# A change to a kernel

A Trainium2 kernel in raw Bass. Each change is traced through the code before it is run; then its result is given, and at the end why.

## The inputs

From the reference program:

~~~python
kernel_name = 'mk_xattn_ffn_d1_seqx_r4_0668e9'
~~~

The reference program's inputs, by name, type and shape:

~~~text
x: float32 [2, 1024, 256]
ctx_768: float32 [2, 77, 192]
L0_xattn_Wq: float32 [256, 512]
L0_xattn_Wk: float32 [192, 512]
L0_xattn_Wv: float32 [192, 512]
L0_xattn_Wo: float32 [512, 256]
L0_xattn_bo: float32 [256]
L0_ffn_w_gate: float32 [1024, 256]
L0_ffn_w_up: float32 [1024, 256]
L0_ffn_w_down: float32 [256, 1024]
~~~

## The kernel

This version passes the check below. Parts that the changes do not touch are left out, as marked.

~~~python
from contextlib import ExitStack
import concourse.bass as bass
from concourse import mybir
F32 = mybir.dt.float32
F32R = mybir.dt.float32r
F16 = mybir.dt.float16
BF16 = mybir.dt.bfloat16
ALU = mybir.AluOpType
ACT = mybir.ActivationFunctionType
AX_X = mybir.AxisListType.X
P = 128
B, S, D = 2, 1024, 256
CTX, DC = 77, 192
H, DH = 8, 64
INNER = H * DH
FF = 1024
PER_BATCH = S // P
TILES = B * PER_BATCH
KD = D // P
KC = 2
PC = DC // KC
HC = INNER // P
ROWS = H * CTX
HALF = ROWS // 2
PT = 5
PAD = PT * P
KF = FF // P
HF = FF // 2
LN_EPS = 1e-5
Q_EPS = 1e-5
SCALE = DH ** -0.5
QMAX = 127.0
F16_ZERO = 1536.0
MAGIC = float(2 ** 23 + 0x6600)
ROUND = float(3 * 2 ** 22)
XG = 4
NG = TILES // XG
WCH = 6
WC = 1024
WARM_UP = 9
def build(nc, x, ctx_t, wq_t, wk, wv, wo, bo, wg_t, wu_t, wd_t, out):
    with ExitStack() as stack:
        def sb(name, shape, dt=F32):
            return stack.enter_context(nc.sbuf_tensor(name, shape, dt))
        def sem(name):
            return stack.enter_context(nc.semaphore(name))
        x_sb = sb("x_sb", [P, TILES, D])
        xc_sb = sb("xc_sb", [P, TILES, D])
        ctx_sb = sb("ctx_sb", [PC, KC, B * CTX])
        wq_sb = sb("wq_sb", [P, HC, D])
        wk_sb = sb("wk_sb", [PC, KC, INNER])
        wv_sb = sb("wv_sb", [PC, KC, INNER])
        wo_sb = sb("wo_sb", [P, HC, D])
        bo_sb = sb("bo_sb", [1, D])
        w_sb = sb("w_sb", [P, WCH, WC])
        w_q = sb("w_q", [P, WCH, WC], BF16)
        ident = sb("ident", [P, P])
        ident16 = sb("ident16", [P, P], F16)
        ones = sb("ones", [P, P])
        bias_row = sb("bias_row", [1, P])
        minus_half = sb("minus_half", [P, TILES])
        kv_t = sb("kv_t", [P, HC, B * CTX])
        v_diag = sb("v_diag", [P, B, HC, 2 * P])
        a_hi = sb("a_hi", [P, B, KD, ROWS], F32R)
        a_lo = sb("a_lo", [P, B, KD, ROWS], F32R)
        bw_hi = sb("bw_hi", [P, B, PT, D], F32R)
        bw_lo = sb("bw_lo", [P, B, PT, D], F32R)
        xn_sb = sb("xn_sb", [P, 2, D])
        xt_hi = sb("xt_hi", [P, 2, KD, P], F32R)
# ... lines 70 to 89 left out
        w_gain = sb("w_gain", [P, 1])
        w_tmp = sb("w_tmp", [P, 2])
        x_amax = sb("x_amax", [P, TILES])
        x_step = sb("x_step", [P, TILES])
        x_inv = sb("x_inv", [P, TILES])
        x_mul = sb("x_mul", [P, TILES])
        x_step2 = sb("x_step2", [P, TILES])
        h_unit = sb("h_unit", [P, TILES])
        x_rounded = sb("x_rounded", [P, 2, D])
        xq_t = sb("xq_t", [P, 2, KD, P], BF16)
        g_relu = sb("g_relu", [P, 2, HF])
        g_sq = sb("g_sq", [P, 2, HF])
        h_sb = sb("h_sb", [P, 2, FF])
        h_least = sb("h_least", [P, TILES])
        h_unit_down = sb("h_unit_down", [P, TILES])
        h_amax = sb("h_amax", [P, 2])
        h_step = sb("h_step", [P, 2])
        h_mul = sb("h_mul", [P, 2])
        y_unit = sb("y_unit", [P, TILES])
        h_rounded = sb("h_rounded", [P, 2, FF])
        hq_t = sb("hq_t", [P, 2, KF, P], BF16)
        bank = [stack.enter_context(nc.psum_tensor(f"bank{n}", [P, 512], F32)) for n in range(8)]
        xt_ps = bank[6][:, 0:KD * P].rearrange("p (k q) -> p k q", k=KD)
        pt_ps = (bank[4][:, 0:3 * P], bank[5][:, 0:2 * P])
        PT_CUT = (slice(0, 3), slice(3, PT))
        ht_ps = [bank[4 + u][:, :].bitcast(F16) for u in range(2)]
        xq_ps = bank[6][:, 0:P].bitcast(F16)
        x_in = [sem(f"x_in{g}") for g in range(NG)]
        kq_in, vo_in, w_in = sem("kq_in"), sem("vo_in"), [sem(f"w_in{n}") for n in range(3)]
        ident_set, consts_set = sem("ident_set"), sem("consts_set")
        k_done, k_copied = sem("k_done"), sem("k_copied")
        v_done, v_copied, v_zeroed = sem("v_done"), sem("v_copied"), sem("v_zeroed")
        a_done, a_hi_done, a_lo_done = sem("a_done"), sem("a_hi_done"), sem("a_lo_done")
        bw_done, bw_hi_done, bw_lo_done = sem("bw_done"), sem("bw_hi_done"), sem("bw_lo_done")
        stats_done, mv_done, ve_done = sem("stats_done"), sem("mv_done"), sem("ve_done")
        rstd_done, xn_done = sem("rstd_done"), sem("xn_done")
        w_abs_done, w_sum_done, w_scaled = sem("w_abs_done"), sem("w_sum_done"), sem("w_scaled")
        w_consts = sem("w_consts")
        w_rounded, w_clipped, w_quantised = sem("w_rounded"), sem("w_clipped"), sem("w_quantised")
        pool_waited, dve_waited = sem("pool_waited"), sem("dve_waited")
        xt_done, xt_hi_done, xt_lo_done = sem("xt_done"), sem("xt_hi_done"), sem("xt_lo_done")
        scores_done, max_done, exp_done = sem("scores_done"), sem("max_done"), sem("exp_done")
        inv_done, probs_done = sem("inv_done"), sem("probs_done")
        pt_done, pt_hi_done, pt_lo_done = sem("pt_done"), sem("pt_hi_done"), sem("pt_lo_done")
        attn_done, x1_done = sem("attn_done"), sem("x1_done")
        stats2_done, ve2_done = sem("stats2_done"), sem("ve2_done")
        agg2_done, rstd2_done = sem("agg2_done"), sem("rstd2_done")
        xc_done, xamax_done = sem("xc_done"), sem("xamax_done")
        xcoef, least_done = sem("xcoef"), sem("least_done")
        xr_done, xqt_done, xqt_copied = sem("xr_done"), sem("xqt_done"), sem("xqt_copied")
        gate_up_done = sem("gate_up_done")
        relu_done, square_done, h_done = sem("relu_done"), sem("square_done"), sem("h_done")
        hamax_done, hstep_done, hmul_done = sem("hamax_done"), sem("hstep_done"), sem("hmul_done")
        yunit_done = sem("yunit_done")
        hr_done, ht_done, ht_copied = sem("hr_done"), sem("ht_done"), sem("ht_copied")
        down_done, y_done, stored = sem("down_done"), sem("y_done"), sem("stored")
        block = stack.enter_context(nc.Block())
        x_view = x.rearrange("b (p i) d -> p i b d", p=P)
        out_view = out.rearrange("b (p i) d -> p i b d", p=P)
        IG = XG // B
        def a_place(g):
            c, n = divmod(g, 4)
            first = n % 2 + 4 * (n // 2)
            return c, bank[g], slice(first, first + 3, 2)
        AG = 4 * KD
        def v_place(c):
            return bank[4 + c // 2][:, (c % 2) * B * CTX:(c % 2 + 1) * B * CTX]
        BW_GROUPS = [(b, kt, min(2, PT - kt), bank[(7, 4, 5)[kt // 2]]) for b in range(B) for kt in range(0, PT, 2)]
        BG = len(BW_GROUPS) // B
        def after(t, n):
            return not isinstance(t, int) or t >= n
        def inside(t):
            return not isinstance(t, int) or 0 <= t < TILES
        @block.sync
        def _(sp):
            def load_x(g):
                for b in range(B):
                    sp.dma_start(x_sb[:, g * XG + b:(g + 1) * XG:B, :],
                                 x_view[:, g * IG:(g + 1) * IG, b, :]).then_inc(x_in[g], 16)
            sp.dma_start(wk_sb[:, :, :], wk.rearrange("(c p) n -> p c n", p=PC)).then_inc(kq_in, 16)
            sp.dma_start(wq_sb[:, :, :], wq_t.rearrange("(c p) n -> p c n", p=P)).then_inc(kq_in, 16)
            load_x(0)
            load_x(1)
            for n, w in enumerate((wg_t, wu_t, wd_t)):
                sp.dma_start(w_sb[:, 2 * n:2 * n + 2, :].rearrange("p c n -> p (c n)").rearrange(
                    "p (k m) -> p k m", m=w.shape[1]), w.rearrange("(k p) m -> p k m", p=P)).then_inc(w_in[n], 16)
            load_x(2)
            load_x(3)
            with sp.Fori(0, PER_BATCH) as i:
                sp.wait_ge(y_done, i * B + B)
                for b in range(B):
                    sp.dma_start(out_view[:, bass.ds(i, 1), b, :],
                                 x_sb[:, bass.ds(i * B + b, 1), :]).then_inc(stored, 16)
            sp.wait_ge(stored, 16 * TILES)
        @block.gpsimd
        def _(pool):
            pool.memset(ident[:, :], 0.0).then_inc(ident_set, 1)
            pool.memset(ident16[:, :], 0.0).then_inc(ident_set, 1)
            pool.wait_ge(ident_set, 2)
            for m in (ident, ident16):
                pool.affine_select(out=m[:, :], in_=m[:, :], compare_op=ALU.not_equal, fill=1.0, base=0,
                                   pattern=[[-1, P]], channel_multiplier=1).then_inc(ident_set, 1)
            pool.memset(minus_half[:, :], -0.5).then_inc(consts_set, 1)
            pool.memset(probs[:, :, ROWS:PAD], 0.0).then_inc(consts_set, 1)
            pool.memset(bias_row[:, :], 0.0).then_inc(consts_set, 1)
            pool.memset(ones[:, :], 1.0).then_inc(consts_set, 1)
            pool.memset(v_diag[:, :, :, :], 0.0).then_inc(v_zeroed, 1)
            pool.wait_ge(consts_set, 4)
            pool.memset(probs[:, :, ROWS:ROWS + 1], 1.0).then_inc(consts_set, 1)
            pool.memset(bias_row[:, ROWS % P:ROWS % P + 1], 1.0).then_inc(consts_set, 1)
            def invert_std(g):
                tiles = slice(g * XG, (g + 1) * XG)
                pool.wait_ge(ve_done, g + 1)
                pool.tensor_tensor(rstd[:, tiles], var_eps[:, tiles], minus_half[:, tiles],
                                   ALU.pow).then_inc(rstd_done, 1)
            def normalise(t, u):
                pool.wait_ge(inv_done, t + 1)
                if after(t, 2):
                    pool.wait_ge(pt_done, 2 * t - 2)
                pool.tensor_tensor(probs[:, u, 0:ROWS].rearrange("p (h j) -> p h j", h=H),
                                   expd[:, u, :].rearrange("p (h j) -> p h j", h=H),
                                   inv_sum[:, u, :].unsqueeze(2).to_broadcast([P, H, CTX]),
                                   ALU.mult).then_inc(probs_done, 1)
            def centre(t, u):
                one = bass.ds(t, 1)
                pool.wait_ge(agg2_done, t + 1)
                pool.sem_inc(pool_waited, 1)
                pool.tensor_tensor(xc_sb[:, one, :], x_sb[:, one, :],
                                   mv2[:, u, 0:1].unsqueeze(1).to_broadcast([P, 1, D]),
                                   ALU.subtract).then_inc(xc_done, 1)
            def invert_std2(half):
                tiles = slice(half * PER_BATCH, (half + 1) * PER_BATCH)
                pool.wait_ge(ve2_done, (half + 1) * PER_BATCH)
                pool.tensor_tensor(rstd2[:, tiles], var_eps2[:, tiles], minus_half[:, tiles],
                                   ALU.pow).then_inc(rstd2_done, 1)
            for g in range(2):
                invert_std(g)
            normalise(0, 0)
            for g in range(2, NG):
                invert_std(g)
            normalise(1, 1)
            with pool.Fori(1, PER_BATCH - 1) as pair:
                t = 2 * pair
                for u in range(2):
                    normalise(t + u, u)
                    centre(t + u - 2, u)
            invert_std2(0)
            for t in range(TILES - 2, TILES + 2):
                if t < TILES:
                    normalise(t, t % 2)
                centre(t - 2, t % 2)
            invert_std2(1)
            def round_h(t, u):
                pool.wait_ge(hmul_done, t + 1)
                if after(t, 2):
                    pool.wait_ge(ht_done, t - 1)
                pool.sem_inc(pool_waited, 1)
                pool.tensor_scalar(h_rounded[:, u, :], h_sb[:, u, :], h_mul[:, u:u + 1], MAGIC, ALU.mult,
                                   ALU.add).then_inc(hr_done, 1)
            round_h(0, 0)
            round_h(1, 1)
            with pool.Fori(1, PER_BATCH) as pair:
                round_h(2 * pair, 0)
                round_h(2 * pair + 1, 1)
        @block.scalar
        def _(act):
            act.dma_start(ctx_sb[:, :, :], ctx_t.rearrange("(c p) n -> p c n", p=PC)).then_inc(kq_in, 16)
            act.dma_start(wv_sb[:, :, :], wv.rearrange("(c p) n -> p c n", p=PC)).then_inc(vo_in, 16)
            act.dma_start(wo_sb[:, :, :], wo.rearrange("(c p) n -> p c n", p=P)).then_inc(vo_in, 16)
            act.dma_start(bo_sb[:, :], bo.rearrange("(a n) -> a n", a=1)).then_inc(vo_in, 16)
            def split_xt(t, u):
                act.wait_ge(xt_done, t + 1)
                act.activation(xt_hi[:, u, :, :], xt_ps, ACT.Copy).then_inc(xt_hi_done, 1)
            def split_pt(t):
                for n in range(2):
                    act.wait_ge(pt_done, 2 * t + n + 1)
                    act.activation(pt_hi[:, PT_CUT[n], :], pt_ps[n].rearrange("p (k q) -> p k q", q=P),
                                   ACT.Copy).then_inc(pt_hi_done, 1)
            def exps(t, u, part):
                if part == 0:
                    act.wait_ge(max_done, t + 1)
                    if after(t, 2):
                        act.wait_ge(probs_done, t - 1)
                for h in range(part * H // 2, (part + 1) * H // 2):
                    ps = bank[2 * u + h // (H // 2)]
                    col = (h % (H // 2)) * CTX
                    last = act.activation(expd[:, u, h * CTX:(h + 1) * CTX], ps[:, col:col + CTX], ACT.Exp,
                                          bias=neg_max[:, u, h:h + 1], accum_out=exp_sum[:, u, h:h + 1])
                if part == 1:
                    last.then_inc(exp_done, 1)
            def split_bw(b):
                for n in range(b * BG, (b + 1) * BG):
                    _, kt, count, ps = BW_GROUPS[n]
                    act.wait_ge(bw_done, n + 1)
                    act.activation(bw_hi[:, b, kt:kt + count, :],
                                   ps[:, 0:count * D].rearrange("p (k d) -> p k d", k=count),
                                   ACT.Copy).then_inc(bw_hi_done, 1)
            def sum_w(n):
                act.wait_ge(w_in[n], 16)
                if n:
                    act.wait_ge(w_abs_done, n)
                act.activation(w_abs[:, :], w_sb[:, 2 * n:2 * n + 2, :].rearrange("p c n -> p (c n)"),
                               ACT.Abs, accum_out=w_sum[:, n:n + 1]).then_inc(w_abs_done, 1)
            def round_w(n):
                act.activation(w_sb[:, bass.ds(n, 1), :], w_sb[:, bass.ds(n, 1), :], ACT.Identity,
                               bias=w_tmp[:, 1:2], scale=w_scale[:, bass.ds(n, 1)]).then_inc(w_rounded, 1)
            def step(t, u):
                split_pt(t)
                if inside(t + 2):
                    exps(t + 2, u, 0)
                if inside(t + 4):
                    split_xt(t + 4, u)
                if inside(t + 2):
                    exps(t + 2, u, 1)
            act.wait_ge(k_done, 1)
            act.activation(kv_t[:, 0:3, :], bank[6][:, 0:3 * B * CTX].rearrange("p (c n) -> p c n", c=3),
                           ACT.Copy).then_inc(k_copied, 1)
            act.activation(kv_t[:, 3, :], bank[7][:, 0:B * CTX], ACT.Copy).then_inc(k_copied, 1)
            for g in range(AG):
                c, ps, heads = a_place(g)
                act.wait_ge(a_done, g + 1)
                act.activation(a_hi[:, :, c, :].rearrange("p b (h j) -> p h b j", h=H)[:, heads],
                               ps[:, 0:2 * B * CTX].rearrange("p (h b j) -> p h b j", h=2, b=B),
                               ACT.Copy, scale=SCALE).then_inc(a_hi_done, 1)
            split_xt(0, 0)
            act.wait_ge(v_done, 1)
            act.wait_ge(v_zeroed, 1)
            for c in range(2):
                for e in range(2):
                    col = (2 * CTX - P) * c + e * CTX
                    act.activation(v_diag[e * DH:(e + 1) * DH, :, c, col:col + CTX],
                                   v_place(c)[e * DH:(e + 1) * DH, :].rearrange("p (b j) -> p b j", b=B),
                                   ACT.Copy).then_inc(v_copied, 1)
            split_xt(1, 1)
            sum_w(0)
# ... lines 325 to 342 left out
            def gate_relu(t, f):
                act.wait_ge(gate_up_done, 2 * t + f + 1)
                if after(t, 1):
                    act.wait_ge(square_done, 2 * t + f - 1)
                act.activation(g_relu[:, f, :], bank[2 * f][:, :], ACT.Relu).then_inc(relu_done, 1)
            def gate_square(t, f):
                act.wait_ge(relu_done, 2 * t + f + 1)
                if after(t, 1):
                    act.wait_ge(h_done, 2 * t + f - 1)
                act.activation(g_sq[:, f, :], g_relu[:, f, :], ACT.Square).then_inc(square_done, 1)
            def copy_ht(t, u):
                act.wait_ge(ht_done, t + 1)
                if after(t, 2):
                    act.wait_ge(down_done, t - 1)
                act.activation(hq_t[:, u, :, :].rearrange("p k q -> p (k q)"), ht_ps[u], ACT.Copy,
                               bias=-F16_ZERO).then_inc(ht_copied, 1)
            def copy_xqt(t, u):
                act.wait_ge(xqt_done, t + 1)
                if after(t, 2):
                    act.wait_ge(gate_up_done, 2 * t - 2)
                act.activation(xq_t[:, u, :, :].rearrange("p k q -> p (k q)"), xq_ps, ACT.Copy,
                               bias=-F16_ZERO).then_inc(xqt_copied, 1)
            def ff_step(t, u):
                if inside(t + 2):
                    gate_relu(t + 2, 0)
                if inside(t + 2):
                    gate_square(t + 2, 0)
                if inside(t + 3):
                    copy_xqt(t + 3, 1 - u)
                if inside(t + 2):
                    gate_relu(t + 2, 1)
                if inside(t + 2):
                    gate_square(t + 2, 1)
                if inside(t):
                    copy_ht(t, u)
            for t in range(TILES - 4, TILES):
                step(t, t % 2)
                if t == TILES - 2:
                    ff_step(-3, 1)
            for t in range(-2, 2):
                ff_step(t, t % 2)
            with act.Fori(1, PER_BATCH - 2) as pair:
                ff_step(2 * pair, 0)
                ff_step(2 * pair + 1, 1)
            for t in range(TILES - 4, TILES):
                ff_step(t, t % 2)
        @block.vector
        def _(dve):
            def ln_stats(g):
                dve.wait_ge(x_in[g], 16 * B)
                for t in range(g * XG, (g + 1) * XG):
                    dve.bn_stats(stats[:, t, :], x_sb[:, t, :]).then_inc(stats_done, 1)
                for t in range(g * XG, (g + 1) * XG):
                    dve.wait_ge(stats_done, t + 1)
                    dve.bn_aggr(mv[:, t, :], stats[:, t, :]).then_inc(mv_done, 1)
                dve.wait_ge(mv_done, (g + 1) * XG)
                dve.tensor_scalar(var_eps[:, g * XG:(g + 1) * XG], mv[:, g * XG:(g + 1) * XG, 1], LN_EPS, None,
                                  ALU.add).then_inc(ve_done, 1)
            def normalise_x(t, u):
                one = bass.ds(t, 1)
                if after(t, 2):
                    dve.wait_ge(xt_done, t - 1)
                dve.tensor_scalar(xn_sb[:, u, :].unsqueeze(1), x_sb[:, one, :],
                                  mv[:, one, 0:1].rearrange("p a b -> p (a b)"), rstd[:, one],
                                  ALU.subtract, ALU.mult).then_inc(xn_done, 1)
            def split_xt(t, u):
                dve.wait_ge(xt_hi_done, t + 1)
                dve.tensor_tensor(xt_lo[:, u, :, :], xt_ps, xt_hi[:, u, :, :].bitcast(F32),
                                  ALU.subtract).then_inc(xt_lo_done, 1)
            def score_max(t, u):
                dve.wait_ge(scores_done, t + 1)
                if after(t, 2):
                    dve.wait_ge(exp_done, t - 1)
                for n in range(2):
                    last = dve.tensor_reduce(neg_max[:, u, n * H // 2:(n + 1) * H // 2],
                                             bank[2 * u + n][:, 0:HALF].rearrange("p (h j) -> p h j", j=CTX),
                                             AX_X, ALU.max, negate=True)
                last.then_inc(max_done, 1)
            def invert(t, u):
                dve.wait_ge(exp_done, t + 1)
                dve.reciprocal(inv_sum[:, u, :], exp_sum[:, u, :]).then_inc(inv_done, 1)
            def split_pt(t):
                for n in range(2):
                    dve.wait_ge(pt_hi_done, 2 * t + n + 1)
                    dve.tensor_tensor(pt_lo[:, PT_CUT[n], :], pt_ps[n].rearrange("p (k q) -> p k q", q=P),
                                      pt_hi[:, PT_CUT[n], :].bitcast(F32), ALU.subtract).then_inc(pt_lo_done, 1)
            def split_bw(b):
                for n in range(b * BG, (b + 1) * BG):
                    _, kt, count, ps = BW_GROUPS[n]
                    dve.wait_ge(bw_hi_done, n + 1)
                    dve.tensor_tensor(bw_lo[:, b, kt:kt + count, :].rearrange("p k d -> p (k d)"), ps[:, 0:count * D],
                                      bw_hi[:, b, kt:kt + count, :].rearrange("p k d -> p (k d)").bitcast(F32),
                                      ALU.subtract).then_inc(bw_lo_done, 1)
            def residual(t, u):
                one = bass.ds(t, 1)
                dve.wait_ge(attn_done, t + 1)
                dve.tensor_tensor(x_sb[:, one, :], x_sb[:, one, :], bank[7][:, 0:D].unsqueeze(1),
                                  ALU.add).then_inc(x1_done, 1)
            def residual_stats(t, u):
                dve.wait_ge(x1_done, t + 1)
                dve.sem_inc(dve_waited, 1)
                dve.bn_stats(stats2[:, u, :].unsqueeze(1), x_sb[:, bass.ds(t, 1), :]).then_inc(stats2_done, 1)
            def aggregate(t, u):
                dve.wait_ge(stats2_done, t + 1)
                if after(t, 2):
                    dve.wait_ge(xc_done, t - 1)
                dve.sem_inc(dve_waited, 1)
                dve.bn_aggr(mv2[:, u, :], stats2[:, u, :]).then_inc(agg2_done, 1)
            def add_eps(t, u):
                dve.wait_ge(agg2_done, t + 1)
                dve.tensor_scalar(var_eps2[:, bass.ds(t, 1)], mv2[:, u, 1:2], LN_EPS, None,
                                  ALU.add).then_inc(ve2_done, 1)
            def magnitude(t):
                one = bass.ds(t, 1)
                dve.wait_ge(xc_done, t + 1)
                dve.tensor_reduce(x_amax[:, one], xc_sb[:, one, :], AX_X, ALU.max,
                                  apply_absolute_value=True).then_inc(xamax_done, 1)
            def clip_w(n):
                one = bass.ds(n, 1)
                dve.wait_ge(w_rounded, n + 1)
                dve.tensor_scalar(w_q[:, one, :], w_sb[:, one, :], ROUND, 1.0, ALU.subtract,
                                  ALU.min).then_inc(w_clipped, 1)
            def clip_w_below(n):
                one = bass.ds(n, 1)
                dve.wait_ge(w_clipped, n + 1)
                dve.tensor_scalar(w_q[:, one, :], w_q[:, one, :], -1.0, None, ALU.max).then_inc(w_quantised, 1)
            def step(t, u):
                if inside(t + 1):
                    invert(t + 1, 1 - u)
                if after(t, 1):
                    residual(t - 1, 1 - u)
                if inside(t + 4):
                    normalise_x(t + 4, u)
                if inside(t):
                    split_pt(t)
                if after(t, 1):
                    residual_stats(t - 1, 1 - u)
                if after(t, 2):
                    magnitude(t - 2)
                if after(t, 1):
                    aggregate(t - 1, 1 - u)
                if inside(t) and inside(t + 3):
                    score_max(t + 3, 1 - u)
                if inside(t + 4):
                    split_xt(t + 4, u)
                if not inside(t):
                    score_max(t + 3, 1 - u)
                if after(t, 1):
                    add_eps(t - 1, 1 - u)
            def quantiser_x(half):
                tiles = slice(half * PER_BATCH, (half + 1) * PER_BATCH)
                base = 8 * half
                dve.wait_ge(xamax_done, (half + 1) * PER_BATCH)
                dve.wait_ge(rstd2_done, half + 1)
                dve.tensor_tensor(x_step[:, tiles], x_amax[:, tiles], rstd2[:, tiles], ALU.mult).then_inc(xcoef, 1)
                dve.wait_ge(xcoef, base + 1)
                dve.tensor_scalar(x_step[:, tiles], x_step[:, tiles], Q_EPS, None, ALU.max).then_inc(xcoef, 1)
                dve.wait_ge(xcoef, base + 2)
                dve.reciprocal(x_inv[:, tiles], x_step[:, tiles]).then_inc(xcoef, 1)
                dve.tensor_tensor(x_step2[:, tiles], x_step[:, tiles], x_step[:, tiles], ALU.mult).then_inc(xcoef, 1)
                dve.wait_ge(xcoef, base + 4)
                dve.scalar_tensor_tensor(x_mul[:, tiles], x_inv[:, tiles], QMAX, rstd2[:, tiles], ALU.mult,
                                         ALU.mult).then_inc(xcoef, 1)
                dve.scalar_tensor_tensor(h_unit[:, tiles], x_step2[:, tiles], w_gain[:, 0:1], x_step[:, tiles],
                                         ALU.mult, ALU.mult).then_inc(xcoef, 1)
                dve.wait_ge(xcoef, base + 6)
                dve.reciprocal(x_inv[:, tiles], h_unit[:, tiles]).then_inc(xcoef, 1)
                dve.tensor_scalar(h_unit_down[:, tiles], h_unit[:, tiles], w_mean[:, 2:3], None,
                                  ALU.mult).then_inc(xcoef, 1)
                dve.wait_ge(xcoef, base + 8)
                dve.tensor_scalar(h_least[:, tiles], x_inv[:, tiles], Q_EPS, None, ALU.mult).then_inc(least_done, 1)
                dve.wait_ge(least_done, half + 1)
            ln_stats(0)
            dve.wait_ge(rstd_done, 1)
            normalise_x(0, 0)
            normalise_x(1, 1)
            for g in range(AG):
# ... lines 520 to 522 left out
                for b in range(B):
                    last = dve.scalar_tensor_tensor(
                        lo[:, b], ps[:, 0:2 * B * CTX].rearrange("p (h b j) -> p b h j", h=2, b=B)[:, b],
                        SCALE, hi[:, b].bitcast(F32), ALU.mult, ALU.subtract)
                last.then_inc(a_lo_done, 1)
            split_xt(0, 0)
            dve.wait_ge(v_done, 1)
# ... lines 530 to 551 left out
            dve.tensor_scalar(w_mean[:, 0:3], bank[6][:, 0:3], 1.0 / (FF * D), Q_EPS, ALU.mult,
                              ALU.max).then_inc(w_consts, 1)
            dve.memset(w_tmp[:, 1:2], ROUND).then_inc(w_consts, 1)
            dve.wait_ge(w_consts, 2)
            dve.reciprocal(w_scale[:, 0:WCH:2], w_mean[:, 0:3]).then_inc(w_consts, 1)
            dve.reciprocal(w_scale[:, 1:WCH:2], w_mean[:, 0:3]).then_inc(w_consts, 1)
            dve.tensor_scalar(w_tmp[:, 0:1], w_mean[:, 0:1], w_mean[:, 0:1], QMAX ** -3, ALU.mult,
                              ALU.mult).then_inc(w_consts, 1)
            dve.wait_ge(w_consts, 5)
            dve.tensor_scalar(w_gain[:, 0:1], w_tmp[:, 0:1], w_mean[:, 1:2], None, ALU.mult).then_inc(w_scaled, 1)
            dve.wait_ge(rstd_done, 2)
            step(0, 0)
            step(1, 1)
            dve.wait_ge(rstd_done, NG)
            with dve.Fori(1, PER_BATCH - 2) as pair:
                step(2 * pair, 0)
                clip_w(pair - 1)
                step(2 * pair + 1, 1)
                clip_w_below(pair - 1)
            def round_x(t, u):
                one = bass.ds(t, 1)
                if after(t, 2):
                    dve.wait_ge(xqt_done, t - 1)
                dve.tensor_scalar(x_rounded[:, u, :].unsqueeze(1), xc_sb[:, one, :], x_mul[:, one], MAGIC, ALU.mult,
                                  ALU.add).then_inc(xr_done, 1)
            def gated(t, u, f):
                dve.wait_ge(square_done, 2 * t + f + 1)
                if f == 0 and after(t, 2):
                    dve.wait_ge(hr_done, t - 1)
                dve.tensor_tensor(h_sb[:, u, f * HF:(f + 1) * HF], bank[2 * f + 1][:, :], g_sq[:, f, :],
                                  ALU.mult).then_inc(h_done, 1)
            def magnitude_h(t, u):
                dve.wait_ge(h_done, 2 * t + 2)
                dve.tensor_reduce(h_amax[:, u:u + 1], h_sb[:, u, :], AX_X, ALU.max,
                                  apply_absolute_value=True).then_inc(hamax_done, 1)
            def step_h(t, u):
                dve.wait_ge(hamax_done, t + 1)
                dve.tensor_scalar(h_step[:, u:u + 1], h_amax[:, u:u + 1], h_least[:, bass.ds(t, 1)], 1.0 / QMAX,
                                  ALU.max, ALU.mult).then_inc(hstep_done, 1)
            def invert_step_h(t, u):
                dve.wait_ge(hstep_done, t + 1)
                if after(t, 2):
                    dve.wait_ge(hr_done, t - 1)
                dve.reciprocal(h_mul[:, u:u + 1], h_step[:, u:u + 1]).then_inc(hmul_done, 1)
            def unit_y(t, u):
                dve.tensor_scalar(y_unit[:, bass.ds(t, 1)], h_step[:, u:u + 1], h_unit_down[:, bass.ds(t, 1)], None,
                                  ALU.mult).then_inc(yunit_done, 1)
            def finish(t, u):
                one = bass.ds(t, 1)
                dve.wait_ge(yunit_done, t + 1)
                dve.wait_ge(down_done, t + 1)
                dve.scalar_tensor_tensor(x_sb[:, one, :], bank[7][:, 0:D].unsqueeze(1), y_unit[:, one],
                                         x_sb[:, one, :], ALU.mult, ALU.add).then_inc(y_done, 1)
            def ff_step(t, u):
                if inside(t + 1) and after(t, -1):
                    gated(t + 1, 1 - u, 1)
                if after(t, 2):
                    finish(t - 2, u)
                if inside(t + 1) and after(t, -1):
                    magnitude_h(t + 1, 1 - u)
                if inside(t + 1) and after(t, -1):
                    step_h(t + 1, 1 - u)
                if inside(t + 2):
                    gated(t + 2, u, 0)
                if inside(t + 1) and after(t, -1):
                    invert_step_h(t + 1, 1 - u)
                if inside(t + 1) and after(t, -1):
                    unit_y(t + 1, 1 - u)
                if inside(t + 4):
                    round_x(t + 4, u)
            for t in range(TILES - 4, TILES):
                step(t, t % 2)
                if t == TILES - 4:
                    clip_w(WCH - 1)
                    clip_w_below(WCH - 1)
                if t == TILES - 3:
                    quantiser_x(0)
                    round_x(0, 0)
                if t == TILES - 2:
                    ff_step(-3, 1)
            last_u = (TILES - 1) % 2
            residual(TILES - 1, last_u)
            residual_stats(TILES - 1, last_u)
            magnitude(TILES - 2)
            aggregate(TILES - 1, last_u)
            add_eps(TILES - 1, last_u)
            ff_step(-2, 0)
            magnitude(TILES - 1)
            for t in range(-1, 2):
                ff_step(t, t % 2)
                if t == 0:
                    quantiser_x(1)
            with dve.Fori(1, PER_BATCH - 2) as pair:
                ff_step(2 * pair, 0)
                ff_step(2 * pair + 1, 1)
            for t in range(TILES - 4, TILES):
                ff_step(t, t % 2)
            for t in range(TILES - 2, TILES):
                finish(t, t % 2)
        @block.tensor
        def _(pe):
            W2 = B * CTX
            def project(w, places, done):
                for c in range(HC):
                    for k in range(KC):
                        last = pe.matmul(places[c], w[:, k, c * P:(c + 1) * P], ctx_sb[:, k, :],
                                         start=(k == 0), stop=(k == KC - 1))
                last.then_inc(done, 1)
            def project_values(b):
                for n in range(b * BG, (b + 1) * BG):
# ... lines 662 to 664 left out
                    for kt in range(first, first + count):
# ... lines 666 to 670 left out
                        if kt == PT - 1:
                            last = pe.matmul(o, bias_row[:, :], bo_sb[:, :], start=False, stop=True)
                    last.then_inc(bw_done, 1)
            def transpose_x(t, u):
                pe.wait_ge(xn_done, t + 1)
                if after(t, 1):
                    pe.wait_ge(xt_lo_done, t)
                for k in range(KD):
                    last = pe.transpose(xt_ps[:, k, :], xn_sb[:, u, k * P:(k + 1) * P], ident[:, :])
                last.then_inc(xt_done, 1)
            def scores(t, u):
                pe.wait_ge(xt_lo_done, t + 1)
# ... lines 683 to 685 left out
                for left, rights in ((xt_hi, (a_hi, a_lo)), (xt_lo, (a_hi,))):
                    for k in range(KD):
                        for right in rights:
# ... lines 689 to 692 left out
                            n += 1
                last.then_inc(scores_done, 1)
            def transpose_p(t, u):
                pe.wait_ge(probs_done, t + 1)
                if after(t, 1):
                    pe.wait_ge(pt_lo_done, 2 * t)
                for n in range(2):
                    for k in range(PT_CUT[n].start, PT_CUT[n].stop):
                        q = (k - PT_CUT[n].start) * P
                        last = pe.transpose(pt_ps[n][:, q:q + P], probs[:, u, k * P:(k + 1) * P], ident[:, :])
                    last.then_inc(pt_done, 1)
            def attend(t, u):
                pe.wait_ge(pt_lo_done, 2 * t + 2)
                if after(t, 1):
                    pe.wait_ge(x1_done, t)
                n = 0
                for left, rights in ((pt_hi, (bw_hi, bw_lo)), (pt_lo, (bw_hi,))):
                    for k in range(PT):
                        for right in rights:
                            last = pe.matmul(bank[7][:, 0:D], left[:, k, :], right[:, u, k, :],
                                             start=(n == 0), stop=(n == 3 * PT - 1))
                            n += 1
                last.then_inc(attn_done, 1)
            def step(t, u):
                transpose_p(t, u)
                if inside(t + 3):
                    scores(t + 3, 1 - u)
                if inside(t + 4):
                    transpose_x(t + 4, u)
                attend(t, u)
# ... lines 723 to 728 left out
            for g in range(AG):
                c, ps, heads = a_place(g)
                for n, h in enumerate(range(heads.start, heads.stop, heads.step)):
                    rows = slice((h % 2) * DH, (h % 2 + 1) * DH)
                    last = pe.matmul(ps[:, n * W2:(n + 1) * W2], wq_sb[rows, h // 2, c * P:(c + 1) * P],
                                     kv_t[rows, h // 2, :], start=True, stop=True)
                last.then_inc(a_done, 1)
            pe.wait_ge(a_lo_done, 6)
            pe.wait_ge(vo_in, 48)
# ... lines 738 to 745 left out
            pe.wait_ge(v_copied, 2 * HC)
            pe.wait_ge(consts_set, 6)
            project_values(0)
            scores(2, 0)
            project_values(1)
            pe.wait_ge(w_abs_done, 3)
            pe.wait_ge(xt_lo_done, 4)
            pe.matmul(bank[6][:, 0:3], ones[:, :], w_sum[:, 0:3], start=True, stop=True).then_inc(w_sum_done, 1)
            pe.wait_ge(bw_lo_done, 2 * BG)
            pe.wait_ge(w_consts, 1)
# ... lines 756 to 760 left out
            def transpose_xq(t, u):
                pe.wait_ge(xr_done, t + 1)
                if after(t, 1):
                    pe.wait_ge(xqt_copied, t)
                for k in range(KD):
                    half_words = x_rounded[:, u, k * P:(k + 1) * P].bitcast(F16)[:, 0:2 * P:2]
                    last = pe.transpose(xq_ps[:, k * P:(k + 1) * P], half_words, ident16[:, :])
                last.then_inc(xqt_done, 1)
            def gate_up(t, u, f):
                if f == 0:
                    pe.wait_ge(xqt_copied, t + 1)
                if after(t, 1):
                    pe.wait_ge(h_done, 2 * t + f - 1)
                for m in range(2):
                    for k in range(KD):
                        last = pe.matmul(bank[2 * f + m][:, :], xq_t[:, u, k, :],
                                         w_q[:, 2 * m + k, f * HF:(f + 1) * HF],
                                         start=(k == 0), stop=(k == KD - 1))
                last.then_inc(gate_up_done, 1)
            def transpose_h(t, u):
                pe.wait_ge(hr_done, t + 1)
                if after(t, 2):
                    pe.wait_ge(ht_copied, t - 1)
                for k in range(KF):
                    half_words = h_rounded[:, u, k * P:(k + 1) * P].bitcast(F16)[:, 0:2 * P:2]
                    last = pe.transpose(ht_ps[u][:, k * P:(k + 1) * P], half_words, ident16[:, :])
                last.then_inc(ht_done, 1)
            def down(t, u):
                pe.wait_ge(ht_copied, t + 1)
                if after(t, 1):
                    pe.wait_ge(y_done, t)
                for k in range(KF):
                    rhs = w_q[:, 4 + k // 4, (k % 4) * D:(k % 4 + 1) * D]
                    last = pe.matmul(bank[7][:, 0:D], hq_t[:, u, k, :], rhs, start=(k == 0), stop=(k == KF - 1))
                last.then_inc(down_done, 1)
            def ff_step(t, u):
                if inside(t + 2):
                    gate_up(t + 2, u, 0)
                if inside(t + 3):
                    transpose_xq(t + 3, 1 - u)
                if inside(t + 2):
                    gate_up(t + 2, u, 1)
                if inside(t):
                    transpose_h(t, u)
                if after(t, 1):
                    down(t - 1, 1 - u)
            for t in range(TILES - 4, TILES):
                step(t, t % 2)
                if t == TILES - 2:
                    pe.wait_ge(xt_lo_done, TILES)
                    ff_step(-3, 1)
            pe.wait_ge(exp_done, TILES)
            pe.wait_ge(w_quantised, WCH)
            ff_step(-2, 0)
            ff_step(-1, 1)
            pe.wait_ge(pt_lo_done, 2 * TILES)
            pe.wait_ge(x1_done, TILES)
            for t in range(2):
                ff_step(t, t)
            with pe.Fori(1, PER_BATCH - 2) as pair:
                ff_step(2 * pair, 0)
                ff_step(2 * pair + 1, 1)
            for t in range(TILES - 4, TILES):
                ff_step(t, t % 2)
            down(TILES - 1, (TILES - 1) % 2)
def kernel(x, ctx_768, L0_xattn_Wq, L0_xattn_Wk, L0_xattn_Wv, L0_xattn_Wo, L0_xattn_bo,
           L0_ffn_w_gate, L0_ffn_w_up, L0_ffn_w_down):
    import numpy as np
# ... lines 829 to 845 left out
    ins = [nc.dram_tensor(k, a.shape, F32, kind="ExternalInput").ap() for k, a in arrays.items()]
    out = nc.dram_tensor("out", (B, S, D), F32, kind="ExternalOutput").ap()
# ... lines 848 to 850 left out
~~~

## The check

Each version is built for the chip and then run in the instruction-level simulator with its race detector on. The run must end, and the outputs must be finite and agree with the reference within bounds. A version can fail by a data race, a semaphore race, a deadlock, NaN or inf, wrong values, a read of memory that it has not written, or a refusal by the build. The simulator fills memory that was never written with NaN and refuses most reads of bytes that still belong to an earlier tile.

## Change 1, to the kernel above

~~~diff
--- before.py
+++ after.py
@@ -53,10 +53,13 @@
         wo_sb = sb("wo_sb", [P, HC, D])
         bo_sb = sb("bo_sb", [1, D])
         w_sb = sb("w_sb", [P, WCH, WC])
-        w_q = sb("w_q", [P, WCH, WC], BF16)
+        w_q = sb("w_q", [P, WCH, WC], F16)
         ident = sb("ident", [P, P])
         ident16 = sb("ident16", [P, P], F16)
         ones = sb("ones", [P, P])
+        ones16 = sb("ones16", [P, 1], F16)
+        offset_row = sb("offset_row", [1, P], F16)
+        down_sum = sb("down_sum", [1, D], F16)
         bias_row = sb("bias_row", [1, P])
         minus_half = sb("minus_half", [P, TILES])
         kv_t = sb("kv_t", [P, HC, B * CTX])
@@ -96,10 +99,10 @@
         x_step2 = sb("x_step2", [P, TILES])
         h_unit = sb("h_unit", [P, TILES])
         x_rounded = sb("x_rounded", [P, 2, D])
-        xq_t = sb("xq_t", [P, 2, KD, P], BF16)
+        xq_t = sb("xq_t", [P, 2, KD, P], F16)
         g_relu = sb("g_relu", [P, 2, HF])
         g_sq = sb("g_sq", [P, 2, HF])
-        h_sb = sb("h_sb", [P, 2, FF])
+        h_sb = sb("h_sb", [P, 2, FF + HF // 2])
         h_least = sb("h_least", [P, TILES])
         h_unit_down = sb("h_unit_down", [P, TILES])
         h_amax = sb("h_amax", [P, 2])
@@ -107,12 +110,13 @@
         h_mul = sb("h_mul", [P, 2])
         y_unit = sb("y_unit", [P, TILES])
         h_rounded = sb("h_rounded", [P, 2, FF])
-        hq_t = sb("hq_t", [P, 2, KF, P], BF16)
+        hq_t = sb("hq_t", [P, 2, KF, P], F16)
         bank = [stack.enter_context(nc.psum_tensor(f"bank{n}", [P, 512], F32)) for n in range(8)]
         xt_ps = bank[6][:, 0:KD * P].rearrange("p (k q) -> p k q", k=KD)
         pt_ps = (bank[4][:, 0:3 * P], bank[5][:, 0:2 * P])
         PT_CUT = (slice(0, 3), slice(3, PT))
         ht_ps = [bank[4 + u][:, :].bitcast(F16) for u in range(2)]
+        down_sum_ps = bank[6][0:1, D:2 * D]
         xq_ps = bank[6][:, 0:P].bitcast(F16)
         x_in = [sem(f"x_in{g}") for g in range(NG)]
         kq_in, vo_in, w_in = sem("kq_in"), sem("vo_in"), [sem(f"w_in{n}") for n in range(3)]
@@ -140,7 +144,9 @@
         gate_up_done = sem("gate_up_done")
         relu_done, square_done, h_done = sem("relu_done"), sem("square_done"), sem("h_done")
         hamax_done, hstep_done, hmul_done = sem("hamax_done"), sem("hstep_done"), sem("hmul_done")
+        hfold_done = sem("hfold_done")
         yunit_done = sem("yunit_done")
+        down_summed, down_sum_set = sem("down_summed"), sem("down_sum_set")
         hr_done, ht_done, ht_copied = sem("hr_done"), sem("ht_done"), sem("ht_copied")
         down_done, y_done, stored = sem("down_done"), sem("y_done"), sem("stored")
         block = stack.enter_context(nc.Block())
@@ -197,6 +203,8 @@
             pool.wait_ge(consts_set, 4)
             pool.memset(probs[:, :, ROWS:ROWS + 1], 1.0).then_inc(consts_set, 1)
             pool.memset(bias_row[:, ROWS % P:ROWS % P + 1], 1.0).then_inc(consts_set, 1)
+            pool.memset(ones16[:, :], 1.0).then_inc(consts_set, 1)
+            pool.memset(offset_row[:, :], -F16_ZERO).then_inc(consts_set, 1)
             def invert_std(g):
                 tiles = slice(g * XG, (g + 1) * XG)
                 pool.wait_ge(ve_done, g + 1)
@@ -222,6 +230,12 @@
                 pool.wait_ge(ve2_done, (half + 1) * PER_BATCH)
                 pool.tensor_tensor(rstd2[:, tiles], var_eps2[:, tiles], minus_half[:, tiles],
                                    ALU.pow).then_inc(rstd2_done, 1)
+            def round_x(t, u):
+                pool.wait_ge(least_done, t // PER_BATCH + 1)
+                if t >= 2:
+                    pool.wait_ge(xqt_done, t - 1)
+                pool.tensor_scalar(x_rounded[:, u, :], xc_sb[:, t, :], x_mul[:, t:t + 1], MAGIC, ALU.mult,
+                                   ALU.add).then_inc(xr_done, 1)
             for g in range(2):
                 invert_std(g)
             normalise(0, 0)
@@ -238,19 +252,41 @@
                 if t < TILES:
                     normalise(t, t % 2)
                 centre(t - 2, t % 2)
+                if t == TILES - 1:
+                    round_x(0, 0)
+                    round_x(1, 1)
             invert_std2(1)
             def round_h(t, u):
                 pool.wait_ge(hmul_done, t + 1)
                 if after(t, 2):
                     pool.wait_ge(ht_done, t - 1)
-                pool.sem_inc(pool_waited, 1)
-                pool.tensor_scalar(h_rounded[:, u, :], h_sb[:, u, :], h_mul[:, u:u + 1], MAGIC, ALU.mult,
+                pool.tensor_scalar(h_rounded[:, u, :], h_sb[:, u, 0:FF], h_mul[:, u:u + 1], MAGIC, ALU.mult,
                                    ALU.add).then_inc(hr_done, 1)
-            round_h(0, 0)
-            round_h(1, 1)
-            with pool.Fori(1, PER_BATCH) as pair:
-                round_h(2 * pair, 0)
-                round_h(2 * pair + 1, 1)
+            def fold_h(t, u):
+                pool.wait_ge(h_done, 2 * t + 1)
+                if after(t, 2):
+                    pool.wait_ge(hamax_done, t - 1)
+                pool.tensor_tensor(h_sb[:, u, FF:FF + HF // 2], h_sb[:, u, 0:HF // 2], h_sb[:, u, HF // 2:HF],
+                                   ALU.abs_max).then_inc(hfold_done, 1)
+            def step_h(t, u):
+                pool.wait_ge(hamax_done, t + 1)
+                if after(t, 2):
+                    pool.wait_ge(hmul_done, t - 1)
+                pool.tensor_scalar(h_step[:, u:u + 1], h_amax[:, u:u + 1], h_least[:, t:t + 1], 1.0 / QMAX,
+                                   ALU.max, ALU.mult).then_inc(hstep_done, 1)
+            def unit_y(t, u):
+                pool.wait_ge(hstep_done, t + 1)
+                pool.tensor_scalar(y_unit[:, t:t + 1], h_step[:, u:u + 1], h_unit_down[:, t:t + 1], None,
+                                   ALU.mult).then_inc(yunit_done, 1)
+            for t in range(-2, TILES):
+                if inside(t + 1):
+                    step_h(t + 1, (t + 1) % 2)
+                    unit_y(t + 1, (t + 1) % 2)
+                    round_h(t + 1, (t + 1) % 2)
+                if inside(t + 2):
+                    fold_h(t + 2, t % 2)
+                if inside(t + 4):
+                    round_x(t + 4, t % 2)
         @block.scalar
         def _(act):
             act.dma_start(ctx_sb[:, :, :], ctx_t.rearrange("(c p) n -> p c n", p=PC)).then_inc(kq_in, 16)
@@ -354,21 +390,13 @@
                 act.wait_ge(ht_done, t + 1)
                 if after(t, 2):
                     act.wait_ge(down_done, t - 1)
-                act.activation(hq_t[:, u, :, :].rearrange("p k q -> p (k q)"), ht_ps[u], ACT.Copy,
-                               bias=-F16_ZERO).then_inc(ht_copied, 1)
-            def copy_xqt(t, u):
-                act.wait_ge(xqt_done, t + 1)
-                if after(t, 2):
-                    act.wait_ge(gate_up_done, 2 * t - 2)
-                act.activation(xq_t[:, u, :, :].rearrange("p k q -> p (k q)"), xq_ps, ACT.Copy,
-                               bias=-F16_ZERO).then_inc(xqt_copied, 1)
+                act.activation(hq_t[:, u, :, :].rearrange("p k q -> p (k q)").bitcast(F32), bank[4 + u][:, :],
+                               ACT.Copy).then_inc(ht_copied, 1)
             def ff_step(t, u):
                 if inside(t + 2):
                     gate_relu(t + 2, 0)
                 if inside(t + 2):
                     gate_square(t + 2, 0)
-                if inside(t + 3):
-                    copy_xqt(t + 3, 1 - u)
                 if inside(t + 2):
                     gate_relu(t + 2, 1)
                 if inside(t + 2):
@@ -377,8 +405,6 @@
                     copy_ht(t, u)
             for t in range(TILES - 4, TILES):
                 step(t, t % 2)
-                if t == TILES - 2:
-                    ff_step(-3, 1)
             for t in range(-2, 2):
                 ff_step(t, t % 2)
             with act.Fori(1, PER_BATCH - 2) as pair:
@@ -568,12 +594,12 @@
                 clip_w(pair - 1)
                 step(2 * pair + 1, 1)
                 clip_w_below(pair - 1)
-            def round_x(t, u):
-                one = bass.ds(t, 1)
-                if after(t, 2):
-                    dve.wait_ge(xqt_done, t - 1)
-                dve.tensor_scalar(x_rounded[:, u, :].unsqueeze(1), xc_sb[:, one, :], x_mul[:, one], MAGIC, ALU.mult,
-                                  ALU.add).then_inc(xr_done, 1)
+            def copy_xqt(t, u):
+                dve.wait_ge(xqt_done, t + 1)
+                if after(t, 2):
+                    dve.wait_ge(gate_up_done, 2 * t - 2)
+                dve.tensor_scalar(xq_t[:, u, :, :].rearrange("p k q -> p (k q)"), xq_ps, -F16_ZERO, None,
+                                  ALU.add).then_inc(xqt_copied, 1)
             def gated(t, u, f):
                 dve.wait_ge(square_done, 2 * t + f + 1)
                 if f == 0 and after(t, 2):
@@ -582,20 +608,14 @@
                                   ALU.mult).then_inc(h_done, 1)
             def magnitude_h(t, u):
                 dve.wait_ge(h_done, 2 * t + 2)
-                dve.tensor_reduce(h_amax[:, u:u + 1], h_sb[:, u, :], AX_X, ALU.max,
+                dve.wait_ge(hfold_done, t + 1)
+                dve.tensor_reduce(h_amax[:, u:u + 1], h_sb[:, u, HF:FF + HF // 2], AX_X, ALU.max,
                                   apply_absolute_value=True).then_inc(hamax_done, 1)
-            def step_h(t, u):
-                dve.wait_ge(hamax_done, t + 1)
-                dve.tensor_scalar(h_step[:, u:u + 1], h_amax[:, u:u + 1], h_least[:, bass.ds(t, 1)], 1.0 / QMAX,
-                                  ALU.max, ALU.mult).then_inc(hstep_done, 1)
             def invert_step_h(t, u):
                 dve.wait_ge(hstep_done, t + 1)
                 if after(t, 2):
                     dve.wait_ge(hr_done, t - 1)
                 dve.reciprocal(h_mul[:, u:u + 1], h_step[:, u:u + 1]).then_inc(hmul_done, 1)
-            def unit_y(t, u):
-                dve.tensor_scalar(y_unit[:, bass.ds(t, 1)], h_step[:, u:u + 1], h_unit_down[:, bass.ds(t, 1)], None,
-                                  ALU.mult).then_inc(yunit_done, 1)
             def finish(t, u):
                 one = bass.ds(t, 1)
                 dve.wait_ge(yunit_done, t + 1)
@@ -609,16 +629,12 @@
                     finish(t - 2, u)
                 if inside(t + 1) and after(t, -1):
                     magnitude_h(t + 1, 1 - u)
-                if inside(t + 1) and after(t, -1):
-                    step_h(t + 1, 1 - u)
                 if inside(t + 2):
                     gated(t + 2, u, 0)
                 if inside(t + 1) and after(t, -1):
                     invert_step_h(t + 1, 1 - u)
-                if inside(t + 1) and after(t, -1):
-                    unit_y(t + 1, 1 - u)
-                if inside(t + 4):
-                    round_x(t + 4, u)
+                if inside(t + 3):
+                    copy_xqt(t + 3, 1 - u)
             for t in range(TILES - 4, TILES):
                 step(t, t % 2)
                 if t == TILES - 4:
@@ -626,16 +642,16 @@
                     clip_w_below(WCH - 1)
                 if t == TILES - 3:
                     quantiser_x(0)
-                    round_x(0, 0)
-                if t == TILES - 2:
-                    ff_step(-3, 1)
             last_u = (TILES - 1) % 2
             residual(TILES - 1, last_u)
             residual_stats(TILES - 1, last_u)
             magnitude(TILES - 2)
             aggregate(TILES - 1, last_u)
             add_eps(TILES - 1, last_u)
+            copy_xqt(0, 0)
             ff_step(-2, 0)
+            dve.wait_ge(down_summed, 1)
+            dve.tensor_copy(down_sum[:, :], down_sum_ps).then_inc(down_sum_set, 1)
             magnitude(TILES - 1)
             for t in range(-1, 2):
                 ff_step(t, t % 2)
@@ -786,12 +802,13 @@
                     last = pe.transpose(ht_ps[u][:, k * P:(k + 1) * P], half_words, ident16[:, :])
                 last.then_inc(ht_done, 1)
             def down(t, u):
+                if after(t, 1):
+                    pe.wait_ge(y_done, t)
+                pe.matmul(bank[7][:, 0:D], offset_row[:, :], down_sum[:, :], start=True, stop=False)
                 pe.wait_ge(ht_copied, t + 1)
-                if after(t, 1):
-                    pe.wait_ge(y_done, t)
                 for k in range(KF):
                     rhs = w_q[:, 4 + k // 4, (k % 4) * D:(k % 4 + 1) * D]
-                    last = pe.matmul(bank[7][:, 0:D], hq_t[:, u, k, :], rhs, start=(k == 0), stop=(k == KF - 1))
+                    last = pe.matmul(bank[7][:, 0:D], hq_t[:, u, k, :], rhs, start=False, stop=(k == KF - 1))
                 last.then_inc(down_done, 1)
             def ff_step(t, u):
                 if inside(t + 2):
@@ -811,10 +828,16 @@
                     ff_step(-3, 1)
             pe.wait_ge(exp_done, TILES)
             pe.wait_ge(w_quantised, WCH)
+            pe.wait_ge(consts_set, 8)
+            for k in range(KF):
+                last = pe.matmul(down_sum_ps, ones16[:, :], w_q[:, 4 + k // 4, (k % 4) * D:(k % 4 + 1) * D],
+                                 start=(k == 0), stop=(k == KF - 1))
+            last.then_inc(down_summed, 1)
             ff_step(-2, 0)
             ff_step(-1, 1)
             pe.wait_ge(pt_lo_done, 2 * TILES)
             pe.wait_ge(x1_done, TILES)
+            pe.wait_ge(down_sum_set, 1)
             for t in range(2):
                 ff_step(t, t)
             with pe.Fori(1, PER_BATCH - 2) as pair:
~~~

### Trace

1. Inventory, in diff order.
- `w_q`, `xq_t`, `hq_t` become F16. New: `ones16`, `offset_row`, `down_sum`; `h_sb` rows grow from 1024 to 1280 floats.
- `down_sum_ps` is bank 6, partition 0, columns 256:512. New semaphores: `hfold_done`, `down_summed`, `down_sum_set`.
- Pool: `consts_set` now reaches 8. Pool takes over `round_x`, `step_h` and `unit_y`, gains `fold_h`, and loses a `pool_waited` increment.
- Scalar: `copy_ht` copies raw fp32 words; `copy_xqt` and `ff_step(-3, 1)` leave.
- Vector: gains `copy_xqt` and the `down_sum` copy; the maximum reads `HF:FF + HF // 2`.
- Tensor: `down` opens with an offset matmul; eight column-sum matmuls follow the attention loop.

2. Number formats. MAGIC leaves a low half of 0x6600 + n, which as fp16 is 1536 + n for |n| ≤ 127. `copy_ht` moves 512 fp32 words, which is 1024 halves. Each word has 0x66xx or 0x65xx on top, a normal fp32, so Copy keeps it. The product then contains 1536·S, S being the column sum of ternary weights over 1024 rows. |S| ≤ 1024 is exact in fp16, and 1536·1024 = 1,572,864. Adding the partial sums stays below 2^24, so -1536·S cancels exactly. `start=True` on the offset matmul and `start=False` on the eight others form one group in bank 7. Values are sound.

3. Shapes. `ones16[:, :]` is [128, 1], giving a [1, 256] output. `offset_row` [1, 128] with `down_sum` [1, 256] gives [128, 256]. No Pool instruction names a PSUM operand. The two-byte PSUM read in `copy_xqt` is legal for VectorE. The writes of `ones16` and `offset_row` are covered by `pe.wait_ge(consts_set, 8)`. The earlier wait for 6 meets Pool increments in queue order; the two new memsets come after the two it wants. SBUF growth is about 3 KiB and the total cannot be formed, since declarations are left out.

4. Does the fold miss any column? `fold_h` combines 0:256 with 256:512 into 1024:1280, and `magnitude_h` reads 512:1280. Every column counts once. It waits for `h_done` 2t+2 and `hfold_done` t+1. The next writer of the fold slot waits for `hamax_done` t-1. The next `gated(t, u, 0)` waits for `hr_done` t-1, whose `round_h(t-2)` is behind the fold on Pool. The buffer holds.

5. Can the moved work lock up? First trip: PE `ff_step(-3, 1)` needs `xr_done` 1. Pool reaches `round_x(0, 0)` after `normalise(15)` (`pt_done` 28) and `centre(13)` (`agg2_done` 14, from DVE step 14), with `least_done` 1 from DVE step 13. None needs PE step 15. Middle trip, DVE `ff_step(4)`: `copy_xqt(7)` needs transpose 7, which follows `gate_up(6, 0)` needing `h_done` 11, given by `gated(5, 1)` earlier in that trip. Pool `round_x(7)` sits after `round_h(4)` and `fold_h(5)`, both already fed. `step_h(5)` follows and releases `invert_step_h(5)`. At t=4 Pool wants `least_done` 2, from `quantiser_x(1)` after DVE trip 0. Last trip: `step_h` stops at 15 and `finish(15)` finds `yunit_done` 16. No cycle.

6. `h_step`: Pool overwrites it after `hmul_done` t-1, and `unit_y(t-2)` is earlier on Pool than `round_h(t-2)`, whose `hr_done` t-1 DVE's `gated(t, u, 0)` waits for before `magnitude_h(t)` gives the `hamax_done` t+1 that `step_h(t)` waits for. `unit_y(t)` itself waits on `hstep_done`. `h_amax` slot u is rewritten only after DVE's `invert_step_h(t-2)` saw `hstep_done`. These close.

7. Bank 6 now has two tenants: `xq_ps` in columns 0:128 and `down_sum_ps` in columns 256:512. The bytes are disjoint, but the Trainium skill's page "PSUM — Partial Sum Buffer" says that TensorE writing and VectorE reading one bank and quadrant together collide even on disjoint columns. What orders them?
PE: `ff_step(-3, 1)` transposes tile 0 into bank 6 and `xqt_done` becomes 1. Then come step(15) and the waits `exp_done` 16, `w_quantised` 6 and `consts_set` 8, and the eight matmuls write bank 6, partition 0.
DVE: step(15), `residual(15)` (`attn_done` 16), statistics, `magnitude(14)`, aggregate, then `copy_xqt(0, 0)`, which waits only for `xqt_done` 1 and reads bank 6 on all 128 partitions.
PE's first wait on `xqt_copied` is in `gate_up(0, 0, 0)`, after the sum matmuls. DVE's wait for `down_summed` comes after the copy. The earlier waits `exp_done` and `w_quantised` say nothing about that copy. Neither access precedes the other by any semaphore. Both become possible once `attend(15)` ends.

8. The second pairing: DVE's `tensor_copy(down_sum, down_sum_ps)` follows `copy_xqt(1, 1)`, which brings `xqt_copied` to 2. PE in `ff_step(-1, 1)` runs `gate_up(1, 1, 0)` (`xqt_copied` 2, `h_done` 1) and then `transpose_xq(2, 0)` (`xr_done` 3, `xqt_copied` 2), writing bank 6. `xr_done` 3 comes from Pool after `fold_h(0)`, which needs `h_done` 1 only. `pe.wait_ge(down_sum_set, 1)` stands after `ff_step(-1, 1)`, too late to cover this. This read and this write are also unordered.

9. Does the transpose damage the sum? It may clear the bank's written-bits, but the sum group has ended by then and its data stays. Values would survive; only the simultaneous access is at fault.

10. Remaining places. `down(0)` is guarded by `x1_done` 16 and `down_sum_set` 1. `gate_up` still waits on `h_done`, and `copy_xqt(t)` on `gate_up_done` 2t-2 before reusing the `xq_t` slot. Scalar losing `ff_step(-3, 1)` removes only the copy of tile 0, which DVE now does.

11. Weighing: arithmetic, counts and progress hold. The fault met first is the PE sum write against the DVE `copy_xqt(0, 0)` read in bank 6, quadrant 0, followed by the pair in step 8. Neither has an ordering edge on any schedule, though actual overlap in time depends on durations, and a check by bytes alone would miss both. The forecast is a data race in the form of a PSUM bank conflict.

Verdict before the run: it fails with a data race (chance of passing: 30 in 100).

### Result

The version was refused by the build.

~~~text
AssertionError: tensor_tensor on nc.gpsimd: abs_max with in0 dt.float32, in1 dt.float32 and out dt.float32 has no Pool-engine datapath: with a floating-point out the Pool engine runs only pow, or add, subtract and mult on floating-point inputs (neuron-cc: NCC_IBIR766 "the Pool engine only supports pow/add/subtract/mult for float TensorTensor", or NCC_IXCG966 / NCC_IXCG083 when in0 is a 32- or 64-bit integer); use nc.vector.tensor_tensor
  line 871, in kernel: build(nc, *ins, out)
  line 190, in build: @block.gpsimd
  line 287, in _: fold_h(t + 2, t % 2)
  line 269, in fold_h: pool.tensor_tensor(h_sb[:, u, FF:FF + HF // 2], h_sb[:, u, 0:HF // 2], h_sb[:, u, HF // 2:HF],
~~~

## Trying a fix

The build stops at `fold_h(t + 2, t % 2)`: `tensor_tensor on nc.gpsimd` with `abs_max`, where `in0`, `in1` and `out` are all `dt.float32`. For a floating-point output the message allows Pool only `pow`, or `add`, `subtract` and `mult`. The change introduced this instruction in `fold_h`; trace step 4 counted its columns and step 3 checked Pool for PSUM operands only, so its operation was never tested. The other printed Pool `tensor_tensor` calls use `pow`, `mult` and `subtract`, so none repeats the slip. A repair must supply the maximum magnitude of columns 0:1024 without that Pool instruction. A fold moved to VectorE would read 256 pairs and leave 768 values to reduce. One `tensor_reduce` over `0:FF` covers the same columns directly, so the fold, its slot and `hfold_done` have no further use.

~~~diff
--- before.py
+++ after.py
@@ -103,5 +103,5 @@
         g_relu = sb("g_relu", [P, 2, HF])
         g_sq = sb("g_sq", [P, 2, HF])
-        h_sb = sb("h_sb", [P, 2, FF + HF // 2])
+        h_sb = sb("h_sb", [P, 2, FF])
         h_least = sb("h_least", [P, TILES])
         h_unit_down = sb("h_unit_down", [P, TILES])
@@ -145,5 +145,4 @@
         relu_done, square_done, h_done = sem("relu_done"), sem("square_done"), sem("h_done")
         hamax_done, hstep_done, hmul_done = sem("hamax_done"), sem("hstep_done"), sem("hmul_done")
-        hfold_done = sem("hfold_done")
         yunit_done = sem("yunit_done")
         down_summed, down_sum_set = sem("down_summed"), sem("down_sum_set")
@@ -263,10 +262,4 @@
                 pool.tensor_scalar(h_rounded[:, u, :], h_sb[:, u, 0:FF], h_mul[:, u:u + 1], MAGIC, ALU.mult,
                                    ALU.add).then_inc(hr_done, 1)
-            def fold_h(t, u):
-                pool.wait_ge(h_done, 2 * t + 1)
-                if after(t, 2):
-                    pool.wait_ge(hamax_done, t - 1)
-                pool.tensor_tensor(h_sb[:, u, FF:FF + HF // 2], h_sb[:, u, 0:HF // 2], h_sb[:, u, HF // 2:HF],
-                                   ALU.abs_max).then_inc(hfold_done, 1)
             def step_h(t, u):
                 pool.wait_ge(hamax_done, t + 1)
@@ -284,6 +277,4 @@
                     unit_y(t + 1, (t + 1) % 2)
                     round_h(t + 1, (t + 1) % 2)
-                if inside(t + 2):
-                    fold_h(t + 2, t % 2)
                 if inside(t + 4):
                     round_x(t + 4, t % 2)
@@ -609,6 +600,5 @@
             def magnitude_h(t, u):
                 dve.wait_ge(h_done, 2 * t + 2)
-                dve.wait_ge(hfold_done, t + 1)
-                dve.tensor_reduce(h_amax[:, u:u + 1], h_sb[:, u, HF:FF + HF // 2], AX_X, ALU.max,
+                dve.tensor_reduce(h_amax[:, u:u + 1], h_sb[:, u, :], AX_X, ALU.max,
                                   apply_absolute_value=True).then_inc(hamax_done, 1)
             def invert_step_h(t, u):
~~~

The refused instruction is gone, and `magnitude_h` waits for both halves through `h_done` 2t+2, as before the change. `h_sb` shrinks by 2 KiB per partition and no wait is left without its increment. The main risk is the bank 6 pairing of trace steps 7 and 8, which the refusal hid: the sum matmuls against `copy_xqt(0, 0)`, and the `down_sum` copy against `transpose_xq(2, 0)`. A detector that goes by bank and quadrant would report it. Chance of passing: 42 in 100.

The patched version failed with a data race.

~~~text
PsumBankConflict: PSUM bank conflict (core 0): DVE READ(bank6) and the earlier PE WRITE(bank6) both use PSUM bank 6, partitions 0-31, and nothing orders them: the earlier instruction is PE instruction #614 and engine DVE is only synchronized with PE instructions through #606. Two engines may not access one 2048-byte PSUM bank within the same 32-partition quadrant at the same time, reads included and whether or not their bytes overlap (here partitions 0-0 on PE and 0-127 on DVE): the bank is one single-ported RAM per partition and the hardware does not arbitrate. On trn2 the NEFF runs to completion and NRT reports TRAINIUM_NC_ERROR_TYPE_PSUM_COLLISION (NRT_EXEC_COMPLETED_WITH_ERR, code 1004), a colliding read can return corrupted data and a colliding Activation or DVE write is mostly dropped; measured for every pairing of a PE write, an Activation read or write and a DVE read or write in one block, clean across quadrants and across banks. Order the two with a semaphore wait, or put them on different banks. (neuron-cc's scheduler fences such pairs, in a pass concourse does not run; Til
~~~

### A second try, on top of the first

The first fault is gone; the bank conflict that it hid now shows. The PE write on partitions 0-0 is the last column-sum matmul: #607 to #614 are likely all eight. The DVE read on 0-127 is `copy_xqt(0, 0)`. It waits for `xqt_done` 1, raised by the transpose before `step(15)`, while the sum matmuls wait for no `xqt_copied`, as step 7 traced. The copy has to end first: `xqt_copied` 1 must precede the sum. The change's placement of the sum in bank 6 set this off. Step 8's pair is the same slip: `tensor_copy(down_sum, down_sum_ps)` can meet `transpose_xq(2, 0)`. The wait for `down_sum_set` must therefore precede `ff_step(-1, 1)`. The printed bank layout shows no spare bank, so ordering is the safer cure. The message is cut at its end, after the advice.

~~~diff
--- before.py
+++ after.py
@@ -820,4 +820,5 @@
             pe.wait_ge(w_quantised, WCH)
             pe.wait_ge(consts_set, 8)
+            pe.wait_ge(xqt_copied, 1)
             for k in range(KF):
                 last = pe.matmul(down_sum_ps, ones16[:, :], w_q[:, 4 + k // 4, (k % 4) * D:(k % 4 + 1) * D],
@@ -825,8 +826,8 @@
             last.then_inc(down_summed, 1)
             ff_step(-2, 0)
+            pe.wait_ge(down_sum_set, 1)
             ff_step(-1, 1)
             pe.wait_ge(pt_lo_done, 2 * TILES)
             pe.wait_ge(x1_done, TILES)
-            pe.wait_ge(down_sum_set, 1)
             for t in range(2):
                 ff_step(t, t)
~~~

The sum now follows the tile 0 copy, and transpose 2 follows the `down_sum` copy. Neither wait closes a cycle: `copy_xqt(0, 0)` needs nothing beyond PE `step(15)`. The `down_sum` copy needs `down_summed` 1 and DVE `ff_step(-2, 0)`, whose `gated(0, 0, 0)` and `copy_xqt(1, 1)` are fed by PE `ff_step(-2, 0)`. The one bank 6 write in between, transpose 1, is waited for by `copy_xqt(1, 1)`. A fault elsewhere in the moved Pool work remains possible. Chance of passing: 82 in 100.

The patched version passed the check.

The pass confirms both repairs together; neither new wait was tested alone, and the patched version was not run on a chip. The patch cures the refusal and both bank 6 pairs. It gives up the Pool fold and some overlap, since `gate_up(1, 1, 0)` also waits for `down_sum_set`. "The printed bank layout shows no spare bank" is false for that moment: after `attend(15)`, banks 4 and 5 are idle until `transpose_h` starts.

## Why change 1 failed

The rule for the refusal comes from the build message: Pool's datapath for `tensor_tensor` depends on the operation together with the dtypes. `sb` makes `h_sb` F32 by default. Before the change no fold existed, and VectorE's `tensor_reduce` took the maximum over the whole row.

The second fault rests on the rule in the Trainium skill's page "PSUM — Partial Sum Buffer": a bank is guarded by bank and quadrant, not by address. Before the change, bank 6 alternated in the feed-forward part between `transpose_xq` and the `xq_ps` copy, through `xqt_done` and `xqt_copied`. The column sum was a second use of the bank, outside that alternation.

On a chip. The build refuses this version, so no program exists and nothing reaches a chip.

The trace in hindsight. Step 3 stopped short. Its "No Pool instruction names a PSUM operand" is true but tested memory only; it never set the operation and dtypes of each new Pool instruction against what Pool can run. Step 4 then proved the coverage and ordering of `fold_h`, assuming it could be built. The printed `ALU.abs_max` and the F32 default of `sb` show the case to anyone who knows the Pool rule.

Step 5 miscounts: `h_done` 11 comes from the first half of tile 5, in DVE's `ff_step(3, 1)`; the second half, `gated(5, 1)` in the step's wording, gives 12. The conclusion about progress is unaffected.

Step 11 is false where it calls the bank 6 pair the fault met first: the build stops before anything runs. Its kind of fault was right for the next one. With the refusal repaired, the run reported the pair of step 7. Step 8's pair follows from the printed code by the same reasoning, but no run reported it separately, and the patched version orders both.

To carry over. When a change adds a `tensor_tensor` on Pool, check its ALU operation together with its input and output dtypes, not only its operands' memory, before tracing semaphores. By this message a floating-point output allows only pow, or add, subtract and mult on floating-point inputs. When a change gives a PSUM bank a second use, order each access by one engine against the other engines' accesses to the same bank and quadrant, even where their columns are disjoint.
